# Sharing the last output update of layer 3's four single-chunk tail parts between the Scalar and Vector engines

A Trainium2 kernel in raw Bass, reviewed for correctness before it was run.

## The reference

~~~python
import numpy as np
import jax
import jax.numpy as jnp
def _softmax(x, axis=-1):
    return jax.nn.softmax(x, axis=axis)
def _gelu(x):
    return jax.nn.gelu(x, approximate=True)
def _silu(x):
    return jax.nn.silu(x)
def _sigmoid(x):
    return jax.nn.sigmoid(x)
def _layernorm(x, axis=-1, eps=1e-05):
    m = jnp.mean(x, axis=axis, keepdims=True)
    v = jnp.var(x, axis=axis, keepdims=True)
    return (x - m) / jnp.sqrt(v + eps)
def _scatter_add(tgt, idx, src, axis=0):
    return tgt.at[idx].add(src)
def _segment_sum(src, seg, n):
    return jax.ops.segment_sum(src, seg, n)
kernel_name = 'mk_adj_preln_d4_adj_r2_c31503'
def setup_inputs(seed: int=0):
    np.random.seed(seed)
    _w = jnp.asarray
    def _rec_inputs():
        import jax
        import jax.numpy as jnp
        _gk = jax.random.key(seed)
        x = -0.000929 + 1 * jax.random.normal(jax.random.fold_in(_gk, 1), (4096, 128), jnp.float32)
        _a = jax.random.bernoulli(jax.random.fold_in(_gk, 2), 0.00195312, (4096, 4096))
        _a = jnp.logical_or(_a, jnp.swapaxes(_a, -1, -2))
        _a = jnp.logical_or(_a, jnp.eye(4096, dtype=bool))
        _af = _a.astype(jnp.float32)
        adj = _af
        return (x, adj)
    x, adj = _rec_inputs()
    def _L0_gnn_setup():
        import jax, jax.numpy as jnp
        import numpy as np
        N, D = (4096, 128)
        EDGE_PROB = 0.005
        COS_EPS = 1e-08
        key = jax.random.key(seed)
        kx, ka = jax.random.split(key)
        x = jax.random.normal(kx, (N, D), dtype=jnp.float32)
        adj = (jax.random.uniform(ka, (N, N)) < EDGE_PROB).astype(jnp.float32)
        return {'t': jnp.float32(0.0), 'x': x, 'adj': adj, 'alpha': jnp.float32(0.5), 'beta': jnp.float32(1.0)}
    _L0_gnn_all = _L0_gnn_setup()
    _L0_gnn_in = {k: v for k, v in _L0_gnn_all.items() if k in ('t', 'alpha', 'beta')}
    del _L0_gnn_all
    def _L1_gnn_setup():
        import jax, jax.numpy as jnp
        import numpy as np
        N = 4096
        F_IN = 128
        F_OUT = 128
        key = jax.random.key(seed)
        k1, k2, k3, k4, k5 = jax.random.split(key, 5)
        x = jax.random.normal(k1, (N, F_IN), dtype=jnp.float32)
        adj = jax.random.uniform(k2, (N, N), dtype=jnp.float32)
        kernel = jax.random.normal(k3, (F_IN, F_OUT), dtype=jnp.float32) * 0.05
        bias = jax.random.normal(k4, (F_OUT,), dtype=jnp.float32) * 0.05
        beta = jax.random.uniform(k5, (N,), dtype=jnp.float32)
        return {'x': x, 'adj': adj, 'kernel': kernel, 'bias': bias, 'beta': beta}
    _L1_gnn_all = _L1_gnn_setup()
    _L1_gnn_in = {k: v for k, v in _L1_gnn_all.items() if k in ('kernel', 'bias', 'beta')}
    del _L1_gnn_all
    def _L2_gnn_setup():
        import jax, jax.numpy as jnp
        import numpy as np
        N = 8192
        C = 128
        F = 128
        key = jax.random.key(seed)
        k1, k2, k3, k4 = jax.random.split(key, 4)
        X = jax.random.normal(k1, (N, C), dtype=jnp.float32)
        adj = jax.random.uniform(k2, (N, N), dtype=jnp.float32)
        W = jax.random.normal(k3, (C, F), dtype=jnp.float32) * 0.05
        b = jax.random.normal(k4, (F,), dtype=jnp.float32) * 0.05
        return {'X': X, 'adj': adj, 'W': W, 'b': b}
    _L2_gnn_all = _L2_gnn_setup()
    _L2_gnn_in = {k: v for k, v in _L2_gnn_all.items() if k in ('W', 'b')}
    del _L2_gnn_all
    def _L3_gnn_setup():
        import jax, jax.numpy as jnp
        import numpy as np
        EPS = 1e-07
        MAX_TANH = 1.0 - 1e-06
        def _norm(v):
            return jnp.maximum(jnp.linalg.norm(v, axis=-1, keepdims=True), EPS)
        def log_map_zero(y):
            n = _norm(y)
            return jnp.arctanh(jnp.clip(n, 0.0, MAX_TANH)) * y / n
        def exp_map_zero(v):
            n = _norm(v)
            return jnp.tanh(n) * v / n
        def h_add(x, y):
            xy = jnp.sum(x * y, axis=-1, keepdims=True)
            x2 = jnp.sum(x * x, axis=-1, keepdims=True)
            y2 = jnp.sum(y * y, axis=-1, keepdims=True)
            num = (1.0 + 2.0 * xy + y2) * x + (1.0 - x2) * y
            den = 1.0 + 2.0 * xy + x2 * y2
            return num / jnp.maximum(den, EPS)
        def h_mul(x, W):
            return exp_map_zero(log_map_zero(x) @ W)
        key = jax.random.key(seed)
        k1, k2, k3, k4 = jax.random.split(key, 4)
        N, F_IN, F_OUT = (4096, 128, 128)
        x = 0.05 * jax.random.normal(k1, (N, F_IN), dtype=jnp.float32)
        a = (jax.random.uniform(k2, (N, N)) < 0.01).astype(jnp.float32)
        adj = a / jnp.maximum(a.sum(axis=1, keepdims=True), 1.0)
        lim_e = np.sqrt(6.0 / (F_IN + F_IN)) * np.sqrt(2.0)
        lim_l = np.sqrt(6.0 / (2 * F_IN + F_OUT)) * np.sqrt(2.0)
        embed = jax.random.uniform(k3, (F_IN, F_IN), minval=-lim_e, maxval=lim_e, dtype=jnp.float32)
        layer = jax.random.uniform(k4, (2 * F_IN, F_OUT), minval=-lim_l, maxval=lim_l, dtype=jnp.float32)
        embed_bias = jnp.zeros((F_IN,), dtype=jnp.float32)
        layer_bias = jnp.zeros((F_OUT,), dtype=jnp.float32)
        return {'x': x, 'adj': adj, 'embed': embed, 'layer': layer, 'embed_bias': embed_bias, 'layer_bias': layer_bias}
    _L3_gnn_all = _L3_gnn_setup()
    _L3_gnn_in = {k: v for k, v in _L3_gnn_all.items() if k in ('embed', 'layer', 'embed_bias', 'layer_bias')}
    del _L3_gnn_all
    return {'x': x, 'adj': adj, 'L0_gnn_t': _L0_gnn_in['t'], 'L0_gnn_alpha': _L0_gnn_in['alpha'], 'L0_gnn_beta': _L0_gnn_in['beta'], 'L1_gnn_kernel': _L1_gnn_in['kernel'], 'L1_gnn_bias': _L1_gnn_in['bias'], 'L1_gnn_beta': _L1_gnn_in['beta'], 'L2_gnn_W': _L2_gnn_in['W'], 'L2_gnn_b': _L2_gnn_in['b'], 'L3_gnn_embed': _L3_gnn_in['embed'], 'L3_gnn_layer': _L3_gnn_in['layer'], 'L3_gnn_embed_bias': _L3_gnn_in['embed_bias'], 'L3_gnn_layer_bias': _L3_gnn_in['layer_bias']}
def reference(x, adj, L0_gnn_t, L0_gnn_alpha, L0_gnn_beta, L1_gnn_kernel, L1_gnn_bias, L1_gnn_beta, L2_gnn_W, L2_gnn_b, L3_gnn_embed, L3_gnn_layer, L3_gnn_embed_bias, L3_gnn_layer_bias):
    import jax
    import jax.numpy as jnp
    def _L0_gnn_ref(t, x, adj, alpha, beta):
        import jax, jax.numpy as jnp
        import numpy as np
        N, D = (4096, 128)
        EDGE_PROB = 0.005
        COS_EPS = 1e-08
        deg = jnp.clip(adj.sum(axis=1), 1.0)
        dis = deg ** (-0.5)
        adj_norm = dis[:, None] * adj * dis[None, :]
        diffusion = adj_norm @ x - x
        norms = jnp.maximum(jnp.linalg.norm(x, axis=-1), COS_EPS)
        sim = x @ x.T / (norms[:, None] * norms[None, :])
        attn = jax.nn.softmax(beta * sim * adj, axis=1)
        attn = jax.lax.stop_gradient(attn)
        return diffusion + jax.nn.sigmoid(alpha) * (attn @ x - x)
    def _L1_gnn_ref(x, adj, kernel, bias, beta):
        import jax, jax.numpy as jnp
        import numpy as np
        N = 4096
        F_IN = 128
        F_OUT = 128
        inv_deg = 1.0 / (jnp.sum(adj, axis=1) + beta)
        agg = adj @ x + beta[:, None] * x
        out = inv_deg[:, None] * agg @ kernel + bias
        return out
    def _L2_gnn_ref(X, adj, W, b):
        import jax, jax.numpy as jnp
        import numpy as np
        N = 8192
        C = 128
        F = 128
        adj_hat = adj + jnp.eye(adj.shape[0], dtype=adj.dtype)
        d_inv_sqrt = 1.0 / jnp.sqrt(jnp.sum(adj_hat, axis=1))
        adj_norm = adj_hat * d_inv_sqrt[:, None] * d_inv_sqrt[None, :]
        out = adj_norm @ (X @ W) + b
        return jax.nn.relu(out)
    def _L3_gnn_ref(x, adj, embed, layer, embed_bias, layer_bias):
        import jax, jax.numpy as jnp
        import numpy as np
        EPS = 1e-07
        MAX_TANH = 1.0 - 1e-06
        def _norm(v):
            return jnp.maximum(jnp.linalg.norm(v, axis=-1, keepdims=True), EPS)
        def log_map_zero(y):
            n = _norm(y)
            return jnp.arctanh(jnp.clip(n, 0.0, MAX_TANH)) * y / n
        def exp_map_zero(v):
            n = _norm(v)
            return jnp.tanh(n) * v / n
        def h_add(x, y):
            xy = jnp.sum(x * y, axis=-1, keepdims=True)
            x2 = jnp.sum(x * x, axis=-1, keepdims=True)
            y2 = jnp.sum(y * y, axis=-1, keepdims=True)
            num = (1.0 + 2.0 * xy + y2) * x + (1.0 - x2) * y
            den = 1.0 + 2.0 * xy + x2 * y2
            return num / jnp.maximum(den, EPS)
        def h_mul(x, W):
            return exp_map_zero(log_map_zero(x) @ W)
        h = h_mul(x, embed)
        h = h_add(h, embed_bias[None, :])
        neigh = exp_map_zero(adj @ log_map_zero(h))
        out = h_mul(jnp.concatenate((x, neigh), axis=1), layer)
        out = h_add(out, layer_bias[None, :])
        return out
    h = jnp.maximum(_layernorm(x, axis=-1), 0.0)
    x = x + _L0_gnn_ref(L0_gnn_t, h, adj, L0_gnn_alpha, L0_gnn_beta)
    h = jnp.maximum(_layernorm(x, axis=-1), 0.0)
    x = x + _L1_gnn_ref(h, adj, L1_gnn_kernel, L1_gnn_bias, L1_gnn_beta)
    h = jnp.maximum(_layernorm(x, axis=-1), 0.0)
    x = x + _L2_gnn_ref(h, adj, L2_gnn_W, L2_gnn_b)
    h = jnp.maximum(_layernorm(x, axis=-1), 0.0)
    x = x + _L3_gnn_ref(h, adj, L3_gnn_embed, L3_gnn_layer, L3_gnn_embed_bias, L3_gnn_layer_bias)
    return x
_drawn_inputs = setup_inputs
def setup_inputs(seed=0):
    import zlib
    import numpy as np
    out = dict(_drawn_inputs(seed))
    spreads = {'L3_gnn_embed_bias': (0.0, 0.8), 'L3_gnn_layer_bias': (0.0, 0.8)}
    factors = {'L1_gnn_beta': 8.0, 'L3_gnn_embed': 3.164}
    for name, (base, spread) in spreads.items():
        noise = np.random.default_rng([zlib.crc32(name.encode()), seed]).standard_normal(out[name].shape)
        drawn = base * np.exp(spread * noise) if base else spread * noise
        out[name] = jnp.asarray(drawn.astype(out[name].dtype))
    for name, factor in factors.items():
        out[name] = (out[name] * factor).astype(out[name].dtype)
    return out
~~~

## The kernel before

This version passed the check below.

Parts that the change does not touch are left out, as marked.

~~~python
from contextlib import ExitStack
import concourse.bass as bass
from concourse import mybir
F32, F16 = mybir.dt.float32, mybir.dt.float16
U8, U16, F8 = mybir.dt.uint8, mybir.dt.uint16, mybir.dt.float8e4
ALU, ACT = mybir.AluOpType, mybir.ActivationFunctionType
N, D = 4096, 128
P = 128
NB = N // P
NP = NB // 2
BC = 4
NCH = NB // BC
CW = BC * P
HALF = N // 2
NG = 4
GB = NB // NG
RING = 4
PAIRS = NP * NCH
BANKS = 3
DUO_BANKS = 9
CAST_AHEAD = 10
EXTRA_CAST_AT = (40, 72)
SLOTS = 4
UNIT = N // 4
TPU = UNIT // 2 // P
UPC = 4 * BC
SUM_AT = [6, 8, 10, 12, 14]
HD_AT = [7, 9, 11, 13, 15]
LOW_AT = [9, 11, 13, 15]
FILL_AT = [27, 28, 29, 30]
TAIL_AT = [1, 2, 4, 5]
DEGREES_AT = {(4, 8): (0, 4), (6, 8): (4, 7), (7, 4): (7, 8)}
ROOT_AT = {(4, 9): 0, (4, 11): 1, (4, 13): 2, (5, 1): 3, (6, 9): 4, (6, 11): 5, (6, 13): 6,
           (7, 5): 7}
H_SCALE = 4096.0
U_SCALE = 16384.0
W_SCALE = 64.0
B_SCALE = 16.0
A_BYTE = 64.0
A_VALUE = 2.0
E_SHIFT = 10.0
LN_EPS, COS_EPS, EPS = 1e-5, 1e-8, 1e-7
MAX_TANH = 1.0 - 1e-6
QUARTERS = ([(0, q) for q in range(7)] + [(1, q) for q in range(7)] + [(0, 7), (1, 7)]
# ... lines 45 to 53 left out
W_AFTER = (W_0, W_1, [15, 20, 29, 35, 46, 51, 61, 67], [24, 26, 33, 35, 42, 49, 57, 64])
T_AFTER = ((), (), [20, 25, 37, 41, 53, 57, 69, 73], ())
V_AFTER = tuple([t + 1 for t in ts] for ts in T_AFTER)
def program(nc, x_in, adj, alpha, beta, l1_kernel, l1_bias, l1_beta, l2_w, l2_b, embed, layer,
            embed_bias, layer_bias, out):
    ctx = ExitStack()
    with ctx:
        def sb(name, shape, dt=F32):
            return ctx.enter_context(nc.sbuf_tensor(name, shape, dt))
        def sem(name):
            return ctx.enter_context(nc.semaphore(name))
        ds = bass.ds
        adj_t = sb("adj_t", [P, NP, N], U16)
        adj_u8 = adj_t[:, :, :].bitcast(U8).rearrange("p c (i t) -> p c i t", t=2)
        adj_f8 = adj_t[:, :, :].bitcast(F8).rearrange("p c (i t) -> p c i t", t=2)
        x = sb("x", [P, NB, D])
        LO, HI = 0, 1
# ... lines 71 to 88 left out
        hs = ep[:, 0:2 * CW].rearrange("p (b r f) -> p b r f", r=2, f=D)
        v0 = ep[:, 2 * CW:6 * CW].bitcast(F32).rearrange("p (b f) -> p b f", f=D)
        act_junk = ep[:, 6 * CW:8 * CW].bitcast(F32).rearrange("p (b f) -> p b f", f=D)
        tmp = bytes8[:, 0, :].bitcast(F32).rearrange("p (b f) -> p b f", f=D)
        ht = bytes8[:, 1, :].bitcast(F16).rearrange("p (b r i) -> p b r i", b=BC, r=2)
        h0f = adj_t[:, :, (NCH - 1) * CW:].bitcast(F32).rearrange("p c (t f) -> p c t f", t=2)
# ... lines 95 to 105 left out
        bias_bc = sb("bias_bc", [P, 4, D])
        l1_bias_bc, l2_b_bc, eb_bc, lb_bc = (bias_bc[:, n, :] for n in range(4))
        scal = sb("scal", [P, 13])
        (alpha_c, beta_c, e_alpha, sig_c, sig_h, x_coef, beta_s, shift_c, y2_embed, y2_layer,
         neg_half, half, ln_first) = (scal[:, n:n + 1] for n in range(13))
        deg_parts = sb("deg_parts", [P, NB, 4])
        cols = sb("cols", [P, 10, NB])
        (deg, dis, inv_deg, beta2, d2, l1b, rs0, nb0, sq_h, norm0) = (
            cols[:, n, :] for n in range(10))
        st = sb("st", [P, GB, 6])
        mv = sb("mv", [P, BC, 2])
        mv0 = sb("mv0", [P, NB, 2])
        small = sb("small", [P, 4, BC])
        rec, ve, rs, nb = (small[:, n, :] for n in range(4))
        PB = 2 * BC
        hyp = att_sb[:, :, :].rearrange("p b f -> p (b f)")[:, 0:26 * PB].rearrange(
            "p (n b) -> p n b", b=PB)
        (n_h, l_h, v_sq, n_v, v_y, a_c, b_c, at_n, at_o, at_t, at_u, at_l, at_w, th_q, th,
         th_a, th_x, x2, a_sq, n_a, n_h2, cat_sq, n_cat, tq, h2_sq, r_a) = (
            hyp[:, n, :] for n in range(26))
        embed16 = att_sb[:, :, :].rearrange("p b f -> p (b f)")[:, 26 * PB:26 * PB + 2 * D].bitcast(
            F16).rearrange("p (r a f) -> p r a f", r=2, a=2)
        ps_s = ctx.enter_context(nc.psum_tensor("ps_s", [P, 4, CW], F32))
        ps_acc = ctx.enter_context(nc.psum_tensor("ps_acc", [P, 2, CW], F32))
        ps_t = ctx.enter_context(nc.psum_tensor("ps_t", [P, 2, CW], F32))
        score_banks = (ps_s[:, 0:2, :], ps_s[:, 2:4, :], ps_t[:, :, :])
        def bank_of(p):
            return p % 2 if p < DUO_BANKS else p % BANKS
        stage4 = stage[:, :, :].rearrange("p a (b n) -> p (a b) n", b=2)
        bytes4 = bytes8[:, :, :].rearrange("p a (b n) -> p (a b) n", b=2)
        def unit_of(n):
            return n // UPC * BC + n % BC, n % UPC // BC
        att_acc = ps_acc[:, :, :].rearrange("p k (b f) -> p (k b) f", b=2)
        w_out = ps_s[:, 0, :].rearrange("p (b f) -> p b f", f=D)
        w_out2 = ps_s[:, :, :].rearrange("p (a r) (b f) -> p a r b f", r=2, f=D)
        prep_out2 = ps_s[:, 2:4, :].rearrange("p a (b r f) -> p (a b) r f", b=2, r=2)
        names = ("params_in stored cast_done ident_ok sig_e col_ok stats_ok "
                 "rstd_ok scale_ok relu_ok hi_ok sq_ok norm_ok split0_ok u_ok ut_ps "
                 "ut_hi_ok ut_ok s_done z_done exp_done ehi_done elo_done e_used acc_free "
                 "pow_in pow_ok hd_sum hd_hi hd_ok agg_done agg_out agg_turned w_done l_stats "
                 "l_rstd l_scale l_relu l_split ht_ps ht_out embed_ok prep_done bias_in hw_out x_done "
                 "h_sq_in n_h_ok v_sq_in n_v_ok h2_sq_in n_h2_ok a_sq_in n_a_ok cat_sq_in "
                 "n_cat_ok tanh_in tanh_out ln_in ln_out h2_ok v_ok v_out split_g loop_in loop_out beta_split beta_in "
                 "x_less x_att").split()
        adj_in = [sem(f"adj_in{n}") for n in range(SLOTS)]
        adj_turned = [sem(f"adj_turned{n}") for n in range(SLOTS)]
        x_loaded = [sem(f"x_loaded{n}") for n in range(NG)]
        (params_in, stored, cast_done, ident_ok, sig_e, col_ok, stats_ok,
         rstd_ok, scale_ok, relu_ok, hi_ok, sq_ok, norm_ok, split0_ok, u_ok, ut_ps,
         ut_hi_ok, ut_ok, s_done, z_done, exp_done, ehi_done, elo_done, e_used, acc_free,
         pow_in, pow_ok, hd_sum, hd_hi, hd_ok, agg_done, agg_out, agg_turned, w_done, l_stats,
         l_rstd, l_scale, l_relu, l_split, ht_ps, ht_out, embed_ok, prep_done, bias_in, hw_out, x_done,
         h_sq_in, n_h_ok, v_sq_in, n_v_ok, h2_sq_in, n_h2_ok, a_sq_in, n_a_ok, cat_sq_in,
         n_cat_ok, tanh_in, tanh_out, ln_in, ln_out, h2_ok, v_ok, v_out, split_g, loop_in, loop_out,
         beta_split,
         beta_in, x_less, x_att) = (
            sem(n) for n in names)
        adj_rows = adj.rearrange("(c p t) n -> p c t n", p=P, t=2)
        x_view = x_in.rearrange("(c p t) f -> p c t f", p=P, t=2)
        out_view = out.rearrange("(c p t) f -> p c t f", p=P, t=2)
        N_PARAMS = 12
        def parts_of(buf):
            return h_c if buf else h_a[:, :, :, 0:D]
        PAIR = slice(0, PB)
        def part_cut(pars):
            return slice(BC * pars[0], BC * (pars[-1] + 1))
        def hd_of(m):
            return hd_f[:, m % 2, :].rearrange("p (b f) -> p b f", f=D)
        def pairs(ap):
            return ap.rearrange("p (c t) f -> p c t f", t=2)
        block = ctx.enter_context(nc.Block())
        @block.sync
        def _(sp):
            for s in (w_done, l_split):
                sp.sem_inc(s, 1)
            for n in range(NG):
                sp.dma_start(x[:, GB * n:GB * (n + 1), :].rearrange("p (c t) f -> p c t f", t=2),
                             x_view[:, GB // 2 * n:GB // 2 * (n + 1), :, :]
                             ).then_inc(x_loaded[n], 16)
            def load_unit(n):
                rows, cq = unit_of(n)
                sp.dma_start(stage4[:, n % SLOTS, :],
                             adj_rows[:, rows // 2, rows % 2, cq * UNIT:(cq + 1) * UNIT]
                             ).then_inc(adj_in[n % SLOTS], 16)
            def turn_unit(n):
                rows, cq = unit_of(n)
                sp.dma_start_transpose(adj_t[:, TPU * cq:TPU * (cq + 1), P * rows:P * (rows + 1)],
                                       bytes4[:, n % SLOTS, :].bitcast(U16)
                                       ).then_inc(adj_turned[n % SLOTS], 16)
            for n in range(SLOTS):
# ... lines 196 to 201 left out
            for m in range(NCH):
                sp.wait_ge(beta_split, m + 1)
                for n in range(2):
                    sp.dma_start_transpose(
                        beta_t[:, BC * m + 2 * n:BC * m + 2 * n + 2, :, :]
                        .rearrange("p k r i -> p (k r) i").bitcast(U16),
                        hs[:, 2 * n:2 * n + 2, :, :].rearrange("p b r f -> p (b r f)")
                        .bitcast(U16)).then_inc(beta_in, 16)
            with sp.Fori(0, NCH) as m:
                sp.wait_ge(x_done, m + 1)
                sp.dma_start(out_view[:, ds(2 * m, 2), :, :], pairs(x[:, ds(BC * m, BC), :])
                             ).then_inc(stored, 16)
            sp.wait_ge(stored, 16 * NCH)
        @block.gpsimd
        def _(pool):
# ... lines 217 to 229 left out
            def power(col, e):
                return g.tensor_tensor(col, col, e.broadcast_to(col.shape), ALU.pow)
            def rstd0(n):
                pool.wait_ge(stats_ok, n + 1)
# ... lines 234 to 337 left out
            roots_of_pair(NCH // 2 - 1)
            def roots_of_part(i, pars, k):
                for par in pars:
                    root(of_chunk(a_sq, par), of_chunk(n_a, par), a_sq_in, n_a_ok,
# ... lines 342 to 351 left out
        def _(act):
            a = nc.scalar
            one = lambda v: v.rearrange("(a n) -> a n", a=1).broadcast_to([P, v.shape[0]])
            for dst, src in ((alpha_c, one(alpha)), (beta_c, one(beta)),
# ... lines 356 to 359 left out
                             (eb_bc, one(embed_bias)), (lb_bc, one(layer_bias))):
                act.dma_start(dst, src).then_inc(params_in, 16)
            act.dma_start(l1b.rearrange("p (c t) -> p c t", t=2),
                          l1_beta.rearrange("(c p t) -> p c t", p=P, t=2)).then_inc(params_in, 16)
            def cast_unit(n):
                rows, cq = unit_of(n)
                act.wait_ge(adj_in[n % SLOTS], (n // SLOTS + 1) * 16)
                if n >= SLOTS:
                    act.wait_ge(adj_turned[n % SLOTS], n // SLOTS * 16)
                a.activation(bytes4[:, n % SLOTS, :], stage4[:, n % SLOTS, :], ACT.Copy,
                             scale=A_BYTE, accum_out=deg_parts[:, rows, cq:cq + 1]
                             ).then_inc(cast_done, 1)
            def relu_quarter(q):
                if q % 2 == 0:
                    act.wait_ge(scale_ok, q + 2)
                for k in range(BC * q, BC * (q + 1)):
                    last = a.activation(h0f[:, k // 2, k % 2, :], x[:, k, :], ACT.Relu,
                                        bias=nb0[:, k:k + 1], scale=rs0[:, k:k + 1])
                last.then_inc(relu_ok, 1)
            def put_ut(q):
                act.wait_ge(ut_ps, q + 1)
                a.activation(u_t[:, HI, CW * q:CW * (q + 1)], ps_t[:, q % 2, :], ACT.Copy
                             ).then_inc(ut_hi_ok, 1)
            def exp_pair(p):
                act.wait_ge(z_done, p + 1)
                if p >= 2:
                    act.wait_ge(elo_done, 2 * (p - 1))
                at = 2 * p % RING
                a.activation(ez[:, at:at + 2, :], score_banks[bank_of(p)], ACT.Exp, scale=beta_s,
                             bias=shift_c).then_inc(exp_done, 1)
            def high_hd(m):
                act.wait_ge(pow_ok, NCH)
                act.wait_ge(hd_sum, m + 1)
                hd = hd_of(m)
                for b in range(BC):
# ... lines 395 to 411 left out
            relu_quarter(5)
            act.wait_ge(params_in, 16 * N_PARAMS)
            a.activation(e_alpha, alpha_c, ACT.Exp, scale=-1.0).then_inc(sig_e, 1)
            cast_unit(5)
            put_ut(2)
# ... lines 417 to 419 left out
            cast_unit(7)
            act.wait_ge(col_ok, 2)
            exp_pair(0)
            relu_quarter(7)
# ... lines 424 to 447 left out
            for p in range(9, PAIRS):
                exp_pair(p)
                for _ in range(2 if p in EXTRA_CAST_AT else 1):
                    if unit == UPC * (NCH - 1):
                        act.wait_ge(x_less, NCH)
                    if unit < UPC * NCH:
                        cast_unit(unit)
# ... lines 455 to 459 left out
            def agg_evac(at, bank):
                act.wait_ge(agg_done, at + 1)
                act.wait_ge(w_done, at + 1)
                a.activation(agg_sb, bank, ACT.Copy,
                             scale=1.0 / (H_SCALE * A_VALUE)).then_inc(agg_out, 1)
            def relu_chunk(m, at):
                act.wait_ge(l_scale, at + 1)
                act.wait_ge(l_split, at + 1)
                for b in range(BC):
                    last = a.activation(hf[:, b, :], x[:, ds(BC * m + b, 1), :]
# ... lines 470 to 472 left out
            def ht_evac(at):
                act.wait_ge(ht_ps, at + 1)
                a.activation(ht.rearrange("p b r i -> p (b r i)"), ps_t[:, 0, :].bitcast(F16),
                             ACT.Copy).then_inc(ht_out, 1)
            def layer0_chunk(m, bank):
                agg_evac(m, bank)
                relu_chunk(m, m)
            act.wait_ge(s_done, PAIRS)
            act.wait_ge(pow_in, 4)
            for m in (0, 1):
                layer0_chunk(m, ps_t[:, m, :])
# ... lines 484 to 486 left out
            with act.Fori(0, NCH // 2) as i:
                for par in range(2):
                    relu_chunk(2 * i + par, NCH + 2 * i + par)
            def squares(src, dst, scale=1.0, ready=None, count=0):
                act.drain()
                if ready is not None:
                    act.wait_ge(ready, count)
                for b in range(BC):
                    last = a.activation(act_junk[:, b, :], src(b), ACT.Square, scale=scale,
                                        accum_out=dst(b))
                return last
            def squares_h(m):
                squares(lambda b: hf[:, b, :], lambda b: sq_h[:, ds(BC * m + b, 1)],
                        scale=1.0 / H_SCALE).then_inc(h_sq_in, 1)
            def prep_evac(m, par):
                act.wait_ge(prep_done, m + 1)
                back = 1.0 / (H_SCALE * W_SCALE)
                a.activation(v0[:, BC * par:BC * (par + 1), :], prep_out2[:, :, 0, :], ACT.Copy,
                             scale=back).then_inc(v_out, 1)
                squares(lambda b: prep_out2[:, b, 0, :],
                        lambda b: v_sq[:, BC * par + b:BC * par + b + 1],
                        scale=back).then_inc(v_sq_in, 1)
                a.activation(hw[:, ds(BC * m, BC), :], prep_out2[:, :, 1, :], ACT.Copy,
                             scale=back).then_inc(hw_out, 1)
            def ln_step(k, cut=PAIR):
                act.wait_ge(ln_in, k)
                a.activation(at_l[:, cut], at_u[:, cut], ACT.Ln).then_inc(ln_out, 1)
            def tanh_step(k, src, cut=PAIR):
                act.wait_ge(tanh_in, k)
                a.activation(th[:, cut], src, ACT.Tanh).then_inc(tanh_out, 1)
            def squares_h2(i):
                for par in range(2):
                    squares(lambda b: g_f[:, BC * par + b, :],
                            lambda b: h2_sq[:, BC * par + b:BC * par + b + 1],
                            ready=h2_ok, count=2 * i + par + 1
                            ).then_inc(h2_sq_in, 1)
            agg_evac(2 * NCH, ps_acc[:, 0, :])
# ... lines 524 to 535 left out
                tanh_step(i + 1, n_v)
                agg_evac(2 * NCH + m, ps_acc[:, 0, :])
                squares_h2(i)
                agg_evac(2 * NCH + m + 1, ps_acc[:, 1, :])
                ln_step(2 * i + 2)
                relu_chunk(m, 2 * NCH + m)
                squares_h(m)
                ht_evac(m)
                relu_chunk(m + 1, 2 * NCH + m + 1)
                squares_h(m + 1)
                prep_evac(m, 0)
            i = NCH // 2 - 1
            ht_evac(NCH - 1)
            ln_step(2 * i + 1)
            prep_evac(NCH - 1, 1)
            tanh_step(i + 1, n_v)
            squares_h2(i)
            ln_step(2 * i + 2)
            def layer3_part(i, pars, k):
                banks = (ps_acc[:, 0, :], ps_acc[:, 1, :], ps_t[:, 1, :], ps_t[:, 0, :])
                for par in pars:
                    agg_evac(3 * NCH + 2 * i + par, banks[(2 * i + par) % 4])
                    squares(lambda b: w_out2[:, par, 1, b, :],
                            lambda b: a_sq[:, BC * par + b:BC * par + b + 1],
                            ready=agg_turned, count=2 * i + par + 1
                            ).then_inc(a_sq_in, 1)
                cut = part_cut(pars)
                tanh_step(NCH // 2 + 2 * k + 1, n_a[:, cut], cut)
                a.activation(ln_first, half, ACT.Ln)
                for par in pars:
                    squares(lambda b: v0[:, BC * par + b, :],
                            lambda b: v_sq[:, BC * par + b:BC * par + b + 1],
                            ready=v_ok, count=2 * i + par + 1
                            ).then_inc(v_sq_in, 1)
                ln_step(NCH + k + 1, cut)
                tanh_step(NCH // 2 + 2 * k + 2, n_v[:, cut], cut)
            for i in range(NCH // 2 - 2):
                layer3_part(i, (0, 1), i)
            for n in range(4):
                layer3_part(NCH // 2 - 2 + n // 2, (n % 2,), NCH // 2 - 2 + n)
        @block.vector
        def _(dve):
            v = nc.vector
            def stats0(n):
                dve.wait_ge(x_loaded[n], 16)
                for k in range(GB):
                    v.bn_stats(st[:, k, :], x[:, GB * n + k, :])
                dve.drain()
                for k in range(GB):
                    v.bn_aggr(mv0[:, GB * n + k, :], st[:, k, :])
                dve.drain()
                v.tensor_scalar(rs0[:, GB * n:GB * (n + 1)], mv0[:, GB * n:GB * (n + 1), 1],
                                LN_EPS, None, ALU.add).then_inc(stats_ok, 1)
            def scale0(n):
                g = slice(GB * n, GB * (n + 1))
                dve.wait_ge(rstd_ok, n + 1)
                v.scalar_tensor_tensor(nb0[:, g], mv0[:, g, 0], -H_SCALE, rs0[:, g], ALU.mult,
                                       ALU.mult).then_inc(scale_ok, 1)
                v.tensor_scalar(rs0[:, g], rs0[:, g], H_SCALE, None, ALU.mult
                                ).then_inc(scale_ok, 1)
            def square_h(q):
                dve.wait_ge(relu_ok, q + 1)
                for b in range(BC):
                    k = BC * q + b
                    h = h0f[:, k // 2, k % 2, :]
                    v.scalar_tensor_tensor(u0f[:, k // 2, k % 2, :], h,
                                           1.0 / (H_SCALE * H_SCALE), h, ALU.mult,
                                           ALU.mult, accum_out=sq_h[:, k:k + 1])
            def norm0_in(n):
                g = slice(GB * n, GB * (n + 1))
                dve.drain()
                v.tensor_scalar(norm0[:, g], sq_h[:, g], COS_EPS * COS_EPS,
                                (H_SCALE / U_SCALE) ** 2, ALU.max, ALU.mult).then_inc(sq_ok, 1)
# ... lines 609 to 619 left out
            def x_minus_h(c, blocks):
                v.scalar_tensor_tensor(pairs(x[:, blocks, :]), h0f[:, c, :, :], x_coef,
                                       pairs(x[:, blocks, :]), ALU.mult, ALU.add
                                       ).then_inc(x_less, 1)
            def beta_columns():
# ... lines 625 to 628 left out
                dve.drain()
                v.tensor_scalar(shift_c, shift_c, E_SHIFT, None, ALU.add).then_inc(col_ok, 1)
            def gate_columns():
                dve.wait_ge(sig_e, 1)
                v.tensor_scalar(sig_c, e_alpha, 1.0, None, ALU.add)
                dve.drain()
                v.reciprocal(sig_c, sig_c)
                dve.drain()
                v.tensor_scalar(sig_h, sig_c, 1.0 / H_SCALE, None, ALU.mult)
                v.tensor_scalar(x_coef, sig_c, 1.0, -1.0 / H_SCALE, ALU.add, ALU.mult)
                dve.drain()
            def z_pair(p):
# ... lines 641 to 661 left out
            def att_tail(c, b):
# ... lines 663 to 666 left out
                v.scalar_tensor_tensor(xb, att_sb[:, b, 0:D], rec[:, b:b + 1], xb,
                                       ALU.mult, ALU.add).then_inc(x_att, 1)
            def degrees(first, end):
                cut = slice(BC * first, BC * end)
# ... lines 671 to 781 left out
            v.scalar_tensor_tensor(embed16[:, LO, :, :], embed_top[:, :, :], W_SCALE,
                                   embed16[:, HI, :, :], ALU.mult, ALU.subtract
                                   ).then_inc(embed_ok, 1)
            v.tensor_scalar(d2, deg, 1.0 / A_BYTE, 1.0, ALU.mult, ALU.add).then_inc(pow_in, 1)
            v.scalar_tensor_tensor(inv_deg, deg, 1.0 / A_BYTE, l1b, ALU.mult, ALU.add)
            dve.drain()
# ... lines 788 to 797 left out
            def norm_stats(m):
# ... lines 799 to 804 left out
                dve.drain()
                v.tensor_scalar(ve, mv[:, :, 1], LN_EPS, None, ALU.add).then_inc(l_stats, 1)
            def norm_scale(L, m):
                dve.wait_ge(l_rstd, NCH * L + m + 1)
# ... lines 809 to 826 left out
            def layer0_step(m, first=False):
# ... lines 828 to 839 left out
                if not first:
                    dve.wait_ge(beta_in, 32 * m)
                split(hs, tmp, beta_split)
            layer0_step(0, True)
# ... lines 844 to 853 left out
            def layer1_step(m, par):
# ... lines 855 to 860 left out
                split_h(1, m)
            dve.wait_ge(beta_in, 32 * NCH)
            with dve.Fori(0, NCH // 2) as i:
                for par in range(2):
                    layer1_step(2 * i + par, par)
            def atanh_begin(n, factor, cut=PAIR, between=lambda step: None):
# ... lines 867 to 875 left out
                dve.drain()
                v.tensor_scalar(at_u[:, cut], at_t[:, cut], 1.0, None, ALU.add).then_inc(ln_in, 1)
                between(0)
                dve.drain()
# ... lines 880 to 890 left out
            def atanh_end(dst, k, cut=PAIR):
                dve.wait_ge(ln_out, k)
                v.tensor_tensor(dst[:, cut], at_l[:, cut], at_w[:, cut], ALU.mult)
                dve.drain()
# ... lines 895 to 897 left out
            def dot_with(y, ready, count):
                for par in (0, 1):
# ... lines 900 to 902 left out
                    dve.drain()
            def exp_map_add(scale, y2, at, k_tanh, pars=(0, 1)):
                cut = part_cut(pars)
                dve.wait_ge(n_v_ok, at + pars[-1] + 1)
                v.tensor_tensor(n_v[:, cut], n_v[:, cut], scale[:, cut], ALU.mult)
                dve.drain()
                v.tensor_scalar(n_v[:, cut], n_v[:, cut], EPS, None, ALU.max).then_inc(tanh_in, 1)
                dve.drain()
                v.reciprocal(th_q[:, cut], n_v[:, cut])
                dve.drain()
                v.tensor_tensor(th_q[:, cut], th_q[:, cut], scale[:, cut], ALU.mult)
                dve.drain()
                dve.wait_ge(tanh_out, k_tanh)
                v.tensor_tensor(th_q[:, cut], th_q[:, cut], th[:, cut], ALU.mult)
                dve.drain()
# ... lines 918 to 920 left out
                dve.drain()
                v.tensor_scalar(a_c[:, cut], th_a[:, cut], 1.0, None, ALU.add)
                v.tensor_tensor(x2[:, cut], th_x[:, cut], th_q[:, cut], ALU.mult)
                dve.drain()
                v.scalar_tensor_tensor(b_c[:, cut], x2[:, cut], y2, a_c[:, cut], ALU.mult, ALU.add)
                v.scalar_tensor_tensor(th_q[:, cut], a_c[:, cut], y2, th_q[:, cut], ALU.add,
                                       ALU.mult)
                v.tensor_scalar(x2[:, cut], x2[:, cut], -1.0, 1.0, ALU.mult, ALU.add)
                dve.drain()
                v.tensor_scalar(b_c[:, cut], b_c[:, cut], EPS, None, ALU.max)
                dve.drain()
                v.reciprocal(b_c[:, cut], b_c[:, cut])
                dve.drain()
                v.tensor_tensor(a_c[:, cut], th_q[:, cut], b_c[:, cut], ALU.mult)
                v.tensor_tensor(b_c[:, cut], b_c[:, cut], x2[:, cut], ALU.mult)
                dve.drain()
            def layer2_x(m):
                dve.wait_ge(w_done, 2 * NCH + m + 2)
                for b in range(BC):
                    v.scalar_tensor_tensor(tmp[:, b, :], w_out[:, b, :],
                                           d2[:, ds(BC * m + b, 1)], l2_b_bc, ALU.mult, ALU.add)
                dve.drain()
                xc = x[:, ds(BC * m, BC), :]
                v.scalar_tensor_tensor(xc, tmp, 0.0, xc, ALU.max, ALU.add)
                dve.drain()
                norm_stats(m)
            def embed_begin(i):
                dve.wait_ge(n_h_ok, 2 * i + 2)
                atanh_begin(n_h, 1.0)
                atanh_end(l_h, 2 * i + 1)
                dot_with(eb_bc, v_out, 2 * i)
                exp_map_add(l_h, y2_embed, 2 * i, i + 1)
                for b in range(PB):
                    v.tensor_scalar(g_f[:, b, :], eb_bc, b_c[:, b:b + 1], None, ALU.mult)
                dve.drain()
                for b in range(PB):
                    last = v.scalar_tensor_tensor(g_f[:, b, :], v0[:, b, :], a_c[:, b:b + 1],
                                                  g_f[:, b, :], ALU.mult, ALU.add)
                    if b % BC == BC - 1:
                        last.then_inc(h2_ok, 1)
            def log_begin(i):
                dve.wait_ge(n_h2_ok, 2 * i + 2)
                atanh_begin(n_h2, H_SCALE)
            def log_end(i, par):
                cut = slice(BC * par, BC * (par + 1))
                v.tensor_tensor(g_f[:, cut, :], g_f[:, cut, :], l_h[:, cut].unsqueeze(2)
                                .broadcast_to([P, BC, D]), ALU.mult)
                dve.drain()
                split(parts_of(0)[:, ds(BC * (2 * i + par), BC), :, :], g_f[:, cut, :], split_g)
            for m in range(2):
                layer2_x(m)
                norm_scale(2, m)
                split_h(2, m)
            with dve.Fori(0, NCH // 2 - 1) as i:
                m = 2 * i + 2
                embed_begin(i)
                layer2_x(m)
                log_begin(i)
                norm_scale(2, m)
                atanh_end(l_h, 2 * i + 2)
                split_h(2, m)
                layer2_x(m + 1)
                log_end(i, 0)
                norm_scale(2, m + 1)
                log_end(i, 1)
                split_h(2, m + 1)
            embed_begin(NCH // 2 - 1)
            log_begin(NCH // 2 - 1)
            atanh_end(l_h, NCH)
            log_end(NCH // 2 - 1, 0)
            log_end(NCH // 2 - 1, 1)
            def layer3_part(i, pars, k):
                cut = part_cut(pars)
                blocks = range(BC * pars[0], BC * (pars[-1] + 1))
                dve.wait_ge(n_a_ok, 2 * i + pars[-1] + 1)
                v.tensor_scalar(n_a[:, cut], n_a[:, cut], EPS, None, ALU.max
                                ).then_inc(tanh_in, 1)
                dve.drain()
                v.reciprocal(r_a[:, cut], n_a[:, cut])
                dve.drain()
                dve.wait_ge(tanh_out, NCH // 2 + 2 * k + 1)
                v.tensor_tensor(tq[:, cut], th[:, cut], r_a[:, cut], ALU.mult)
                dve.drain()
                v.tensor_tensor(cat_sq[:, cut], tq[:, cut], a_sq[:, cut], ALU.mult)
                dve.drain()
                v.tensor_tensor(cat_sq[:, cut], cat_sq[:, cut], tq[:, cut], ALU.mult)
                dve.drain()
                v.tensor_tensor(cat_sq[:, cut], cat_sq[:, cut],
                                sq_h[:, ds(PB * i + cut.start, len(blocks))], ALU.add
                                ).then_inc(cat_sq_in, 1)
                dve.wait_ge(w_done, 3 * NCH + 2 * i + pars[-1] + 2)
                for b in blocks:
                    last = v.scalar_tensor_tensor(v0[:, b, :], w_out2[:, b // BC, 0, b % BC, :],
                                                  tq[:, b:b + 1],
                                                  hw[:, ds(PB * i + b, 1), :]
                                                  .rearrange("p a f -> p (a f)"),
                                                  ALU.mult, ALU.add)
                    if b % BC == BC - 1:
                        last.then_inc(v_ok, 1)
                dve.drain()
                dve.wait_ge(n_cat_ok, k + 1)
                dve.wait_ge(v_ok, 2 * i + pars[-1] + 1)
                def dots(step):
                    for par in pars:
                        dot(lb_bc, BC * par + step, g_f[:, BC * par + step, :])
                atanh_begin(n_cat, 1.0, cut, dots)
                atanh_end(l_h, NCH + k + 1, cut)
                exp_map_add(l_h, y2_layer, NCH + 2 * i, NCH // 2 + 2 * k + 2, pars)
                for par in pars:
                    for b in range(BC * par, BC * (par + 1)):
                        xb = x[:, ds(PB * i + b, 1), :].rearrange("p a f -> p (a f)")
                        v.scalar_tensor_tensor(xb, lb_bc, b_c[:, b:b + 1], xb, ALU.mult, ALU.add)
                    dve.drain()
                    for b in range(BC * par, BC * (par + 1)):
                        xb = x[:, ds(PB * i + b, 1), :].rearrange("p a f -> p (a f)")
                        last = v.scalar_tensor_tensor(xb, v0[:, b, :], a_c[:, b:b + 1], xb,
                                                      ALU.mult, ALU.add)
                    last.then_inc(x_done, 1)
            with dve.Fori(0, NCH // 2 - 2) as i:
                layer3_part(i, (0, 1), i)
            for n in range(4):
                layer3_part(NCH // 2 - 2 + n // 2, (n % 2,), NCH // 2 - 2 + n)
        @block.tensor
        def _(pe):
            t = nc.tensor
            pe.wait_ge(ident_ok, 10)
            def turn_u(q):
                pe.wait_ge(u_ok, q + 1)
                if q >= 2:
                    pe.wait_ge(ut_ok, q - 1)
                for k in range(BC * q, BC * (q + 1)):
                    last = t.transpose(ps_t[:, q % 2, P * (k % BC):P * (k % BC + 1)],
                                       u0f[:, k // 2, k % 2, :], ident32)
                last.then_inc(ut_ps, 1)
            def scores(p):
                c = p // NP
                before = [o for o in range(max(0, p - BANKS), p) if bank_of(o) == bank_of(p)]
                if before:
                    pe.wait_ge(exp_done, before[-1] + 1)
                if p < NP:
                    pe.wait_ge(ut_ok, NCH if bank_of(p) == 2 else 2 * (p % NP) // BC + 1)
                for k in (2 * (p % NP), 2 * (p % NP) + 1):
                    for n, (rj, ri) in enumerate(((HI, HI), (HI, LO), (LO, HI))):
                        last = t.matmul(score_banks[bank_of(p)][:, k % 2, :],
                                        u_t[:, rj, P * k:P * (k + 1)],
# ... lines 1066 to 1115 left out
            def aggregate(L, c, q):
# ... lines 1117 to 1140 left out
                if L >= 2 and q == c:
                    pe.wait_ge((loop_in, loop_out)[L - 2], c + 1)
                for k in range(BC * q, BC * (q + 1)):
                    for r in (LO, HI):
# ... lines 1145 to 1158 left out
            def weights(L, m):
# ... lines 1160 to 1171 left out
                else:
# ... lines 1173 to 1176 left out
                    else:
                        pe.wait_ge(v_ok, m - 1)
                    for b in range(BC):
                        last = t.transpose(w_out2[:, m % 2, 1, b, :],
# ... lines 1181 to 1216 left out
_INS = ["x", "adj", "L0_gnn_alpha", "L0_gnn_beta", "L1_gnn_kernel", "L1_gnn_bias", "L1_gnn_beta",
        "L2_gnn_W", "L2_gnn_b", "L3_gnn_embed", "L3_gnn_layer", "L3_gnn_embed_bias",
        "L3_gnn_layer_bias"]
def kernel(**inputs):
# ... lines 1221 to 1225 left out
    for n in _INS:
# ... lines 1227 to 1229 left out
        args.append(nc.dram_tensor(f"in_{n}", v.shape, mybir.dt.from_np(v.dtype),
                                   kind="ExternalInput").ap())
    out = nc.dram_tensor("out_0", (N, D), F32, kind="ExternalOutput").ap()
# ... lines 1233 to 1236 left out
~~~

## The change

In the last four layer-3 parts, each covering one chunk of four blocks, the residual update `x += b_c * bias + a_c * v0` ran entirely on the Vector engine. The change has the Scalar engine form `a_c * v0` into `tmp` while the Vector engine adds the bias term. One wide Vector add then replaces four per-block multiply-adds. Two new semaphores, `a_ok` and `av_ok`, hand the coefficients over and hand the product back, with the aim of shortening the end of the kernel.

~~~diff
--- before.py
+++ after.py
@@ -144,9 +144,9 @@
                  "ut_hi_ok ut_ok s_done z_done exp_done ehi_done elo_done e_used acc_free "
                  "pow_in pow_ok hd_sum hd_hi hd_ok agg_done agg_out agg_turned w_done l_stats "
                  "l_rstd l_scale l_relu l_split ht_ps ht_out embed_ok prep_done bias_in hw_out x_done "
                  "h_sq_in n_h_ok v_sq_in n_v_ok h2_sq_in n_h2_ok a_sq_in n_a_ok cat_sq_in "
-                 "n_cat_ok tanh_in tanh_out ln_in ln_out h2_ok v_ok v_out split_g loop_in loop_out beta_split beta_in "
+                 "n_cat_ok tanh_in tanh_out ln_in ln_out h2_ok v_ok v_out split_g a_ok av_ok loop_in loop_out beta_split beta_in "
                  "x_less x_att").split()
         adj_in = [sem(f"adj_in{n}") for n in range(SLOTS)]
         adj_turned = [sem(f"adj_turned{n}") for n in range(SLOTS)]
         x_loaded = [sem(f"x_loaded{n}") for n in range(NG)]
@@ -155,9 +155,10 @@
          ut_hi_ok, ut_ok, s_done, z_done, exp_done, ehi_done, elo_done, e_used, acc_free,
          pow_in, pow_ok, hd_sum, hd_hi, hd_ok, agg_done, agg_out, agg_turned, w_done, l_stats,
          l_rstd, l_scale, l_relu, l_split, ht_ps, ht_out, embed_ok, prep_done, bias_in, hw_out, x_done,
          h_sq_in, n_h_ok, v_sq_in, n_v_ok, h2_sq_in, n_h2_ok, a_sq_in, n_a_ok, cat_sq_in,
-         n_cat_ok, tanh_in, tanh_out, ln_in, ln_out, h2_ok, v_ok, v_out, split_g, loop_in, loop_out,
+         n_cat_ok, tanh_in, tanh_out, ln_in, ln_out, h2_ok, v_ok, v_out, split_g, a_ok, av_ok,
+         loop_in, loop_out,
          beta_split,
          beta_in, x_less, x_att) = (
             sem(n) for n in names)
         adj_rows = adj.rearrange("(c p t) n -> p c t n", p=P, t=2)
@@ -568,8 +569,14 @@
                             ready=v_ok, count=2 * i + par + 1
                             ).then_inc(v_sq_in, 1)
                 ln_step(NCH + k + 1, cut)
                 tanh_step(NCH // 2 + 2 * k + 2, n_v[:, cut], cut)
+                if len(pars) == 1:
+                    act.wait_ge(a_ok, k - NCH // 2 + 3)
+                    for b in range(BC):
+                        last = a.activation(tmp[:, b, :], v0[:, BC * pars[0] + b, :], ACT.Copy,
+                                            scale=a_c[:, BC * pars[0] + b:BC * pars[0] + b + 1])
+                    last.then_inc(av_ok, 1)
             for i in range(NCH // 2 - 2):
                 layer3_part(i, (0, 1), i)
             for n in range(4):
                 layer3_part(NCH // 2 - 2 + n // 2, (n % 2,), NCH // 2 - 2 + n)
@@ -988,8 +995,17 @@
             log_begin(NCH // 2 - 1)
             atanh_end(l_h, NCH)
             log_end(NCH // 2 - 1, 0)
             log_end(NCH // 2 - 1, 1)
+            def part_end(i, par, k):
+                v.drain().then_inc(a_ok, 1)
+                for b in range(BC * par, BC * (par + 1)):
+                    xb = x[:, ds(PB * i + b, 1), :].rearrange("p a f -> p (a f)")
+                    v.scalar_tensor_tensor(xb, lb_bc, b_c[:, b:b + 1], xb, ALU.mult, ALU.add)
+                dve.drain()
+                dve.wait_ge(av_ok, k - NCH // 2 + 3)
+                xc = x[:, ds(PB * i + BC * par, BC), :]
+                v.tensor_tensor(xc, xc, tmp, ALU.add).then_inc(x_done, 1)
             def layer3_part(i, pars, k):
                 cut = part_cut(pars)
                 blocks = range(BC * pars[0], BC * (pars[-1] + 1))
                 dve.wait_ge(n_a_ok, 2 * i + pars[-1] + 1)
@@ -1025,8 +1041,11 @@
                         dot(lb_bc, BC * par + step, g_f[:, BC * par + step, :])
                 atanh_begin(n_cat, 1.0, cut, dots)
                 atanh_end(l_h, NCH + k + 1, cut)
                 exp_map_add(l_h, y2_layer, NCH + 2 * i, NCH // 2 + 2 * k + 2, pars)
+                if len(pars) == 1:
+                    part_end(i, pars[0], k)
+                    return
                 for par in pars:
                     for b in range(BC * par, BC * (par + 1)):
                         xb = x[:, ds(PB * i + b, 1), :].rearrange("p a f -> p (a f)")
                         v.scalar_tensor_tensor(xb, lb_bc, b_c[:, b:b + 1], xb, ALU.mult, ALU.add)
~~~

## The check

The check is the build for the chip, then a run in the instruction-level simulator with its race detector on. The run must end, and the outputs must be finite and agree with the reference within bounds. The ways it can end:

A. it passes
B. a data race: two accesses to the same memory (SBUF, PSUM or DRAM) that nothing orders, a PSUM bank conflict among them
C. a semaphore race: a wait that different increments can meet, or an increment or clear that is not ordered with a wait and can change what the wait sees
D. deadlock or hang: instructions wait on each other for ever, whether the build finds the cycle, the simulator stops, or the run times out
E. NaN or inf turns up in an output or on the way
F. wrong values: finite, but they differ from the reference by more than the check allows
G. a read of memory that was never written or still holds another tile's data, or an access out of bounds
H. the build refuses the kernel: no space, an operand or instruction that the hardware rules do not allow, or a check of the builder such as low-precision accumulation
I. the chip stops the program with an error

## The review, before the run

**Semaphore lists.** The string `names` gains `a_ok av_ok` after `split_g`, and the unpacking tuple gains them in the same place. No other semaphore shifts.

**Counts.** `NCH // 2` is 4. The single parts run with `k = 2, 3, 4, 5` on both engines, so `k - NCH // 2 + 3` gives 1, 2, 3, 4. Vector raises `a_ok` once per part through `v.drain().then_inc(a_ok, 1)`. Scalar raises `av_ok` once per part on the last of four activations. Each semaphore has one incrementing engine. The looped calls use `pars == (0, 1)` and skip the new code on both sides. `x_done` still gets one increment per chunk: four from the loop's two trips and four from the tail, which matches the store loop's `x_done, m + 1`.

**Deadlock.** Scalar now stops on `a_ok` at the end of a part.
- Before that point it has issued everything Vector needs to get there: `agg_evac`, both `squares`, `ln_step`, and both `tanh_step` calls, the second of which raises the `tanh_out` that `exp_map_add` waits for.
- Vector's `w_done` wait, `3 * NCH + 2 * i + pars[-1] + 2`, needs only the current chunk's weights. That chunk's `agg_evac` is already past.
- Vector waits on `av_ok` only after raising `a_ok`, so the two waits are not circular.
- The next part's `agg_evac` starts later than before, but nothing in the current part needs it.

**`tmp`.** It is `bytes8[:, 0, :]` as float32, 2048 bytes, hence `[P, 4, 128]`.
- Its earlier visible users are the cast/turn traffic and Vector's layer 0 to 2 steps. Vector's later writes there already had to be ordered after the transposing DMAs, and the first `a_ok` follows all of them.
- Between parts, Vector reads `tmp` in `v.tensor_tensor(xc, xc, tmp, ALU.add)`. The next part's `v.drain()` follows that read in Vector order, and Scalar overwrites `tmp` only after that drain's increment. One buffer is enough.
- `ht` is the other half of `bytes8`.
- `agg_sb` is allocated out of view, but it cannot alias `tmp`. In layer 2, `agg_evac(2 * NCH + m + 1, ...)` and `layer2_x(m)` can run at the same time, and that passed the race detector.

**`a_c` and `v0`.** Scalar reads `a_c` after a drain that follows its last write.
- The next part writes the other parity's columns and blocks, and only after Vector has waited on `av_ok`. Reuse of the same parity two parts later is therefore ordered too.
- `v0` is complete before `v_ok`, and that wait precedes the new read.

**`x`.** The bias update is followed by `dve.drain()` before the wide add reads `xc`. The chunk slice `ds(PB * i + BC * par, BC)` covers exactly the four blocks just updated. The store waits on `x_done`, which now sits on the wide add, the final writer.

**Completion of four activations by one increment.** Scalar runs in order, and `relu_quarter` already relies on `last.then_inc` in the same way.

**Shapes and numerics.** All operands are fp32 with 128 partitions. The result is still `(x + b*bias) + a*v`, with the product rounded before the add. Any difference is at fp32 rounding level. `Copy` is present in every activation set according to the Trainium skill (ScalarE: Activation LUTs), so it is available after `Tanh`. No PSUM access is added.

**Least trusted place.** Two builder forms deserve the least trust: `ACT.Copy` with a `[P, 1]` pointer as `scale`, and chaining an increment on `v.drain()`. Visible code uses a pointer scale with `Relu` and an immediate scale with `Copy`. The skill describes scale as an immediate or a per-partition pointer. It also names a drain as a valid carrier of a completion increment (PSUM page). Both forms look legal, and failure of either would be a build refusal.

Chances: A 92%, B 2.5%, C 0.5%, D 1.5%, E 0.5%, F 1%, G 0.5%, H 1.3%, I 0.2%.

Forecast: A

## The result

The version passed the check.

## An earlier try

An earlier version of this change failed with a data race:

~~~text
RaceCondition: Single-core race (core 0)
WRITE(e_parts) without proper synchronization with prior op READ(e_parts) which is DVE instruction #1499, but this WRITE is only synchronized with DVE instructions through #1494.
Prior Instruction I-5269 : DVE TensorTensor wait:S[av_ok]>=1 out=[dt.float32@x_set+2048:[[4096, 128], [1, 512]]] in=[dt.float32@x_set+2048:[[4096, 128], [1, 512]], dt.float32@e_parts_set+1536:[[2048, 128], [1, 512]]] op=AluOpType.add  update:S[x_done]++1
Current Instruction I-2796 : ACT Activation wait:S[agg_turned]>=6 out=[dt.float32@e_parts_set+1536:[[2048, 128], [1, 128]], dt.float32@att_sb_set+148:[[516, 128], [1, 1]]] in=[dt.float32@ps_s_set+1536:[[2048, 128], [1, 128]], 0, 1, 0] func=ActivationFunctionType.Square 
~~~

From that version to this one:

~~~diff
--- before.py
+++ after.py
@@ -567,19 +567,19 @@
                     squares(lambda b: v0[:, BC * par + b, :],
                             lambda b: v_sq[:, BC * par + b:BC * par + b + 1],
                             ready=v_ok, count=2 * i + par + 1
                             ).then_inc(v_sq_in, 1)
                 ln_step(NCH + k + 1, cut)
                 tanh_step(NCH // 2 + 2 * k + 2, n_v[:, cut], cut)
                 if len(pars) == 1:
                     act.wait_ge(a_ok, k - NCH // 2 + 3)
                     for b in range(BC):
-                        last = a.activation(act_junk[:, b, :], v0[:, BC * pars[0] + b, :], ACT.Copy,
+                        last = a.activation(tmp[:, b, :], v0[:, BC * pars[0] + b, :], ACT.Copy,
                                             scale=a_c[:, BC * pars[0] + b:BC * pars[0] + b + 1])
                     last.then_inc(av_ok, 1)
             for i in range(NCH // 2 - 2):
                 layer3_part(i, (0, 1), i)
             for n in range(4):
                 layer3_part(NCH // 2 - 2 + n // 2, (n % 2,), NCH // 2 - 2 + n)
         @block.vector
         def _(dve):
             v = nc.vector
@@ -998,19 +998,19 @@
             log_end(NCH // 2 - 1, 1)
             def part_end(i, par, k):
                 v.drain().then_inc(a_ok, 1)
                 for b in range(BC * par, BC * (par + 1)):
                     xb = x[:, ds(PB * i + b, 1), :].rearrange("p a f -> p (a f)")
                     v.scalar_tensor_tensor(xb, lb_bc, b_c[:, b:b + 1], xb, ALU.mult, ALU.add)
                 dve.drain()
                 dve.wait_ge(av_ok, k - NCH // 2 + 3)
                 xc = x[:, ds(PB * i + BC * par, BC), :]
-                v.tensor_tensor(xc, xc, act_junk, ALU.add).then_inc(x_done, 1)
+                v.tensor_tensor(xc, xc, tmp, ALU.add).then_inc(x_done, 1)
             def layer3_part(i, pars, k):
                 cut = part_cut(pars)
                 blocks = range(BC * pars[0], BC * (pars[-1] + 1))
                 dve.wait_ge(n_a_ok, 2 * i + pars[-1] + 1)
                 v.tensor_scalar(n_a[:, cut], n_a[:, cut], EPS, None, ALU.max
                                 ).then_inc(tanh_in, 1)
                 dve.drain()
                 v.reciprocal(r_a[:, cut], n_a[:, cut])
                 dve.drain()
~~~

## Which parts matter

Each of these was run through the same check:

- the change without its part at lines 148 to 148 (from `"n_cat_ok tanh_in tanh_out ln_in ln_out h2_ok v_ok v_out split_g loop_`) of the kernel before: was refused by the build ("ValueError: not enough values to unpack (expected 72, got 70) /   line 1252, in kernel: program(nc, *args, out) /   line 153, in program: (params_in, stored, cast_done, ident_ok, sig_e, col_ok, stats_ok,")
- the change without its part at lines 572 to 572 (from `for i in range(NCH // 2 - 2):`) of the kernel before: deadlocked ("DeadlockException: Deadlock detected! / simulate(): machine quiescent with 18 timeline(s) still parked — deadlock: /   core 0 I-12313: parked on SemWait { wait: SyncWait { sync_type: semaphore, id: 143, ant_name: Some("agg_out"), wait_mode: sem_ge_imm, wait_value: Some(31), wait_reg: None }, receive_overhead_ns: 12 }")

## Why

**The handoff buffer is the decisive place.** The earlier try differs from this version only in it: `act_junk` on both sides instead of `tmp`. It failed with a race, and this version passed.

The counts place that race. The prior instruction waits `S[av_ok]>=1`. From `k - NCH // 2 + 3` with `NCH // 2` = 4, that is `k` = 2, the first single part (`i` = 2, `par` = 0). Its `x_set+2048` agrees: block `PB * i + BC * par` = 16, times 128 floats. The current instruction waits `S[agg_turned]>=6`. From `2 * i + par + 1`, that is `i` = 2, `par` = 1, the next part.

In that next part Scalar's `squares(...)` for `a_sq` writes `act_junk` right after `agg_evac`. Its wait there is on `agg_turned`. The last thing Scalar had learned from Vector was `a_ok`, raised before Vector's wide add, so nothing made Scalar wait for that read. Before the change, the visible code only wrote `act_junk`, from Scalar, and each `squares(...)` begins with `act.drain()`, so its reuse did no harm. A reader on another engine changed that.

**Why `tmp` holds.** In the single parts Scalar writes `tmp` only in the new copies, after `act.wait_ge(a_ok, k - NCH // 2 + 3)`. On Vector, each `v.drain().then_inc(a_ok, 1)` comes after the previous part's `v.tensor_tensor(xc, xc, tmp, ALU.add)`. So the wait that delivers fresh `a_c` also frees the buffer, and one buffer is enough. In the other direction, `dve.wait_ge(av_ok, ...)` stands before the add.

**Coefficients and `v0`.** `a_c` is written in `exp_map_add`, before the drain that raises `a_ok`. The next part writes the other parity's columns and blocks. The same parity returns two parts later, after Vector has waited for `av_ok`.

**`x`.** The four bias updates are followed by `dve.drain()`, then the wide add over the same four blocks. `x_done` sits on the add, the last writer. Leaving it on the bias updates would let the store start early (not run).

**Counts.** `k` is 2 to 5, so both waits ask for 1 to 4, and each semaphore gets one increment per part. The loop's two trips pass `(0, 1)` and skip the new code.

**The parts left out.** Without the two new names the build stops: "not enough values to unpack (expected 72, got 70)".

Without Scalar's block, nothing raises `av_ok`. In code order Vector stands in the first single part, at its `av_ok` wait. Scalar can go on to the second single part, where `tanh_step` needs a `tanh_in` that Vector raises only after that wait. The printed waiter wants `agg_out` at 31. With one increment per `at`, that is `agg_evac` with `at` = 30, in the third single part, which lies behind Scalar's blocked step. So the `agg_out` waiter waits for Scalar, Scalar for Vector, and Vector for an increment that no longer exists. The engine of the printed waiter is not named, and the consumer of `agg_out` lies in lines left out.

**Not settled.** No run isolates the drain that carries `a_ok`, the drain before the wide add, or the return that skips the old update. The size of the numerical error and any time saved are not shown.

## On a chip

The new code leans on drains to finish Vector writes: one carries `a_ok`, the other separates the bias updates from the wide add. The Trainium skill's PSUM page says a drain waits for the engine to go fully idle and may carry an increment, while its VectorE page measures stale same-engine reads when nothing separates two operations. No chip run is shown, so behaviour and any speedup there stay open.

## The review in hindsight

The forecast was right. The deciding step was the bullet saying that the next part's `v.drain()` follows Vector's read of `tmp`, and that "Scalar overwrites `tmp` only after that drain's increment. One buffer is enough." The earlier try failed for lack of exactly this order, with a different buffer. The count of `k` as 2 to 5 and the argument that the two waits are not circular also hold.

One flaw is in the ranking. The review gave the least trust to two builder forms, the pointer `scale` on `ACT.Copy` and the increment on `v.drain()`. The earlier try used both forms and reached the race detector, so the build had accepted them. The fragile choice was which scratch buffer carries the product: `act_junk`, also float32 and four blocks wide, looks like a natural candidate, but Scalar rewrites it early in every part.

## What to carry to other kernels

When a scratch buffer written by one engine gains a reader on another, list every later write to that buffer and find the wait that puts each one after the new read. A junk output of an accumulating activation counts as such a write. A release raised before the read does not by itself order the next overwrite after that read; check that the overwrite waits, directly or through another engine, for something raised once the read has finished. Match every new wait with its incrementing instruction: without Scalar's block the kernel deadlocked.
